# A change to a kernel

A Trainium2 kernel in raw Bass. Each change is traced through the code before it is run; then its result is given, and at the end why.

## The inputs

The reference program's inputs, by name, type and shape:

~~~text
x: float32 [4, 512, 128]
ctx_1024: float32 [4, 32, 128]
mask_BxSxS2_bf1: bool [4, 512, 32]
mask_BxS2_bf1: bool [4, 32]
mask_BxS2_ff1: float32 [4, 32]
L0_xattn_qkv_w: float32 [384, 128]
L0_xattn_qkv_b: float32 [384]
L0_xattn_sa_out_w: float32 [128, 128]
L0_xattn_sa_out_b: float32 [128]
L0_xattn_in_proj_w: float32 [384, 128]
L0_xattn_in_proj_b: float32 [384]
L0_xattn_mha_out_w: float32 [128, 128]
L0_xattn_mha_out_b: float32 [128]
L0_xattn_lin1_w: float32 [512, 128]
L0_xattn_lin1_b: float32 [512]
L0_xattn_lin2_w: float32 [128, 512]
L0_xattn_lin2_b: float32 [128]
L0_xattn_ln1_g: float32 [128]
L0_xattn_ln1_b: float32 [128]
L0_xattn_ln2_g: float32 [128]
L0_xattn_ln2_b: float32 [128]
L0_xattn_ln3_g: float32 [128]
L0_xattn_ln3_b: float32 [128]
L0_ffn_w_switch: float32 [128, 8]
L0_ffn_b_switch: float32 [8]
L0_ffn_w1: float32 [8, 128, 512]
L0_ffn_b1: float32 [8, 512]
L0_ffn_w2: float32 [8, 512, 128]
L0_ffn_b2: float32 [8, 128]
L1_xattn_Wq: float32 [128, 128]
L1_xattn_Wkv: float32 [128, 256]
L1_xattn_Wo: float32 [128, 128]
L1_ffn_slot_query: float32 [1, 16, 128]
L1_ffn_d_Wq: float32 [128, 128]
L1_ffn_d_Wk: float32 [128, 128]
L1_ffn_d_Wv: float32 [128, 128]
L1_ffn_d_Wo: float32 [128, 128]
L1_ffn_d_bq: float32 [128]
L1_ffn_d_bk: float32 [128]
L1_ffn_d_bv: float32 [128]
L1_ffn_d_bo: float32 [128]
L1_ffn_c_Wq: float32 [128, 128]
L1_ffn_c_Wk: float32 [128, 128]
L1_ffn_c_Wv: float32 [128, 128]
L1_ffn_c_Wo: float32 [128, 128]
L1_ffn_c_bq: float32 [128]
L1_ffn_c_bk: float32 [128]
L1_ffn_c_bv: float32 [128]
L1_ffn_c_bo: float32 [128]
L1_ffn_e_ln_g: float32 [16, 128]
L1_ffn_e_ln_b: float32 [16, 128]
L1_ffn_e_W1: float32 [16, 128, 512]
L1_ffn_e_b1: float32 [16, 512]
L1_ffn_e_Wg: float32 [16, 128, 512]
L1_ffn_e_bg: float32 [16, 512]
L1_ffn_e_W2: float32 [16, 512, 128]
L1_ffn_e_b2: float32 [16, 128]
L2_xattn_Wq: float32 [64, 128]
L2_xattn_Wk: float32 [64, 128]
L2_xattn_Wv: float32 [64, 128]
L2_xattn_Wout: float32 [128, 64]
L2_ffn_w_g: float32 [128, 8]
L2_ffn_c_fc: float32 [8, 128, 512]
L2_ffn_c_proj: float32 [8, 512, 128]
L3_xattn_wq: float32 [128, 128]
L3_xattn_bq: float32 [128]
L3_xattn_wk: float32 [128, 128]
L3_xattn_bk: float32 [128]
L3_xattn_wv: float32 [128, 128]
L3_xattn_bv: float32 [128]
L3_xattn_wo: float32 [128, 128]
L3_xattn_bo: float32 [128]
L3_ffn_router_w: float32 [8, 128]
L3_ffn_w1: float32 [8, 128, 256]
L3_ffn_b1: float32 [8, 256]
L3_ffn_w2: float32 [8, 256, 128]
L3_ffn_b2: float32 [8, 128]
~~~

## The kernel

This version passes the check below. Parts that the changes do not touch are left out, as marked.

~~~python
from contextlib import ExitStack
import numpy as np
import concourse.bass as bass
from concourse import mybir
ALU = mybir.AluOpType
ACT = mybir.ActivationFunctionType
AX = mybir.AxisListType
F32 = mybir.dt.float32
BF16 = mybir.dt.bfloat16
F32R = mybir.dt.float32r
U8 = mybir.dt.uint8
U32 = mybir.dt.uint32
P = 128
B = 4
S = 512
# ... lines 16 to 19 left out
SE = 16
# ... lines 21 to 27 left out
ATT = {
    "L0": dict(H=8, nk=NK, dh=16, scale=16 ** -0.5),
    "L1": dict(H=2, nk=NK, dh=64, scale=64 ** -0.5),
    "CB": dict(H=16, nk=SLOTS, dh=8, scale=8 ** -0.5),
    "L2": dict(H=1, nk=NK, dh=64, scale=64 ** -0.5),
    "L3": dict(H=16, nk=NK, dh=8, scale=8 ** -0.5),
}
for _a in ATT.values():
    _a["PD"] = _a["H"] * _a["dh"]
    _a["R"] = _a["H"] * _a["nk"]
    _a["RB"] = min(P, _a["R"])
    _a["G"] = _a["R"] // _a["RB"]
    _a["hb"] = _a["RB"] // _a["nk"]
# ... lines 41 to 43 left out
BY_DIM = ("L0", "CB", "L3")
BY_TOKEN = {"L0": (0, 1, 2, 3), "CB": (0, 1, 2, 3), "L3": (3,)}
def attention(n):
    a = ATT[n]
    return ([("score", n, u) for u in range(a["nu"])] + [("maxima", n)]
            + [("prob", n, g) for g in range(0, a["G"], a["at_once"])] + [("mix", n), ("turn", "mix" + n, D, None, None)])
def folded(n):
    return [("fscore", n), ("fsoft", n), ("turn", "soft", ATT[n]["H"], None, None), ("fout", n)]
def banks_used(q):
    return ATT[q[1]]["at_once"] if q[0] == "prob" else 1 if q[0] == "up" else 0
SEQ0 = [("stats", None, "x"), ("scale", "xn"), ("fuse",), ("turn", "xn", D, None, None), ("keys",), ("out", "L0so"),
        ("stats", "out", "r"), ("scale", "xn"), ("turn", "xn", D, "1", "mo"), ("heads",), ("project", "L0q"),
        *attention("L0"),
        ("out", "L0o"),
        ("stats", "out", "r"), ("scale", "xn"), ("turn", "xn", D, "2", "l2"), *[("up", f) for f in range(4)], ("down",),
        ("stats", "out", "r"), ("scale", "x3"), ("gain",), ("stats", "x3", "x"), ("scale", "xn"),
        ("turn", "xn", D, None, None), ("router", "wr0"),
        ("choose", "m0"), ("count", "m0"), ("place", "m0"), ("invert",)]
# ... lines 62 to 68 stand in the diff
SEQ3 = [("sum",), ("stats", "m2", "x"), ("scale", "xn"), ("turn", "xn", D, None, "L3"), ("project", "L3q"), *attention("L3"),
        ("out", "L3o"), ("stats", "out", "x"), ("scale", "xn"), ("turn", "xn", D, None, None), ("router", "wr3"), ("gap",), ("first",)]
AHEAD = 2 * B
LEAD = 6
# ... lines 73 to 81 left out
WHOLE_TURN = sum(q[0] == "turn" for q in SEQ0 + SEQ1 + SEQ2) - 1
LAST_TURN = sum(q[0] == "turn" for q in SEQ0 + SEQ1 + SEQ2 + SEQ3) - 1
TURNS_TO_SLOTS = sum(q[0] == "turn" for q in SEQ0 + SEQ1)
ALL_TURNS = [q[1] for q in SEQ0 + SEQ1 + SEQ2 + SEQ3 if q[0] == "turn"]
# ... lines 86 to 90 left out
def wavefront(make, seq, late=None):
    stages = [make[name](*how) if name in make else None for name, *how in seq]
# ... lines 93 to 99 left out
SQUARES = [("L0v", 128), ("L0so", 128), ("L0q", 128), ("L0k", 128), ("L0mv", 128), ("L0o", 128),
# ... lines 101 to 105 left out
           ("CBq", 128), ("CBk", 128), ("CBv", 128), ("CBo", 128),
# ... lines 107 to 121 left out
QK = SE // 4
# ... lines 123 to 125 left out
def slot_rows(a):
# ... lines 127 to 131 left out
def places(fields):
    at, out = 0, {}
# ... lines 134 to 172 left out
def build(nc, ins, out):
    ctx = ExitStack()
    with ctx:
# ... lines 176 to 211 left out
        SLOT_BUFS = 12
# ... lines 213 to 217 left out
        KB, KR, VB = {}, {}, {}
# ... lines 219 to 299 left out
        hrow = vr[:, 0, :]
        eb2 = sb("eb2", [P, D])
        oT = sb("oT", [P, B, SLOTS])
        flat = big[:, :, :, :].rearrange("p a b n -> p (a b n)")
# ... lines 304 to 310 stand in the diff
        xgT = flat[:, 1290:2570].rearrange("p (g n) -> p g n", g=2)
        xg_high = bigR[:, :, :, :].rearrange("p a b n -> p (a b n)")[:, 1290:2570].rearrange("p (g n) -> p g n", g=2)
        xg_low = xTR[:, :, :].rearrange("p a b -> p (a b)")[:, 0:1280].rearrange("p (g n) -> p g n", g=2)
        hid = flat[:, 2570:7690].rearrange("p (g f n) -> p g f n", g=2, f=4)
        yg0 = flat[:, 0:2048].rearrange("p (c d) -> p c d", c=B * C)
        yg = flat[:, 0:4096].rearrange("p (t k c d) -> p t k c d", t=B, k=2, c=C)
# ... lines 317 to 321 left out
        ps = [ctx.enter_context(nc.psum_tensor(f"ps{i}", [P, 512], F32)) for i in range(8)]
# ... lines 323 to 349 left out
        qR_ready = sem("qR_ready")
        proj_mm, proj_ready = sem("proj_mm"), sem("proj_ready")
        out_mm = sem("out_mm")
        kv_rep, k_mm, k_sb, v_mm, v_sb, kv_ready = (sem(n) for n in ("kv_rep", "k_mm", "k_sb", "v_mm", "v_sb", "kv_ready"))
# ... lines 354 to 366 left out
        kb_ready, kr_ready, b3_in, split = sem("kb_ready"), sem("kr_ready"), sem("b3_in"), sem("split")
# ... lines 368 to 370 left out
        slot_mm, slot_rows, slot_zero, e_h, e_silu, ey_use = (
            sem(n) for n in ("slot_mm", "slot_rows", "slot_zero", "e_h", "e_silu", "ey_use"))
# ... lines 373 to 379 left out
        def K(name):
            return con[:, slice(*CON_AT[name])]
        ident = K("ident")
        def bc(ap, shape, axes):
            for i in axes:
                ap = ap.unsqueeze(i)
            return ap.to_broadcast(shape)
# ... lines 387 to 389 left out
        KV = {"L0": 0, "CB": 1, "L3": 2}
# ... lines 391 to 394 left out
        def by_expert(ap):
            return ap.rearrange("p (k m) -> p k m", m=QT)[:, :, 0:P].rearrange("p k (j c) -> p k j c", c=32)[:, :, :, 0:B]
        def slot_cols(ap, order):
            return ap.rearrange(f"p (j k b) -> p {order}", j=4, b=B)
        def slot_unit(j):
            i, at = j // 3 % SLOT_BUFS, slice(512 * (j % 3), 512 * (j % 3) + 512)
# ... lines 401 to 436 left out
        def _(sp):
# ... lines 438 to 502 left out
            sp.dma_start(eb1, ins["eb1"]).then_inc(rows_eb_out, 16)
            sp.dma_start(ebg, ins["ebg"]).then_inc(rows_eb_out, 16)
# ... lines 505 to 516 left out
        def _(pe):
# ... lines 518 to 523 left out
            def turn(src, width, affine, fold):
# ... lines 525 to 529 left out
                def stage(t):
# ... lines 531 to 539 left out
                    if k == 0 and t == B - 1:
                        pe.wait_ge(k_sb, 1)
                        pe.wait_ge(v_sb, 1)
# ... lines 543 to 547 left out
            def project(name):
                k = n["turn"] - 1
                n["proj"] += 1
                w = wq[name]
                width = w.shape[1]
                def stage(t):
                    pe.wait_ge(xT_ready, turns(k, t))
                    mm(ps[2 * t + 1][0:width, :], w, xT[:, t, :], start=True, stop=True).then_inc(proj_mm, 1)
                return stage
# ... lines 557 to 574 left out
                def stage(t):
                    if f == 0:
                        pe.wait_ge(xT_ready, turns(k, t))
                        pe.wait_ge(ld_w2, 32)
                    if f >= 2:
                        pe.wait_ge(blk_sb[t], blk - 1)
                    mm(ps[2 * t + 1 - f % 2][:, :], W("L0l1")[:, cols(f)], xT[:, t, :], start=True, stop=True).then_inc(blk_mm[t], 1)
# ... lines 582 to 584 left out
                def stage(t):
                    pe.wait_ge(blk_sb[t], blk)
                    for c in range(C):
                        for f in range(4):
                            last = mm(ps[2 * t + 1][:, cols(c)], big[:, f, t, cols(c)], W("L0l2")[:, cols(f)], start=f == 0, stop=f == 3)
                    last.then_inc(out_mm, 1)
                return stage
            def score(name, u):
                a = ATT[name]
                R, H, cpu, PD = (a[i] for i in ("R", "H", "cpu", "PD"))
                proj, smax, n_att = n["proj"] - 1, n["smax"], n["att"]
# ... lines 596 to 602 stand in the diff
                            pe.wait_ge(set_up, 3)
                    if u >= 2:
                        pe.wait_ge(s_max[t], smax - 1)
                    for i in range(cpu):
                        o = ps[2 * t + u % 2][:, i * R:(i + 1) * R]
                        if name == "L3":
                            mm(o, row0_r[:, :].to_broadcast([P, P]), bc(m3r[:, t, :], [P, H, NK], [1]), start=True, stop=False)
                        last = mm(o, qR[0:PD, t, cols(u * cpu + i)], KR[name][0:PD, t, 0:R], start=name != "L3", stop=True)
                    last.then_inc(s_mm[t], 1)
                return stage
            def maxima(name):
                H, smax = ATT[name]["H"], n["smax"]
                def stage(t):
                    pe.wait_ge(s_max[t], smax)
                    for c in range(C):
                        last = nc.tensor.transpose(ps[2 * t][0:H, cols(c)], mx[:, C * t + c, 0:H], ident)
                    last.then_inc(m_turned, 1)
                n["att"] += 1
                return stage
            def prob(name, g0):
                a = ATT[name]
                RB, H, PD, m = (a[i] for i in ("RB", "H", "PD", "at_once"))
                att, blk = n["att"] - 1, n["blk"]
                n["blk"] += m
                rows = PD // a["G"]
                def stage(t):
# ... lines 629 to 634 left out
                    for g in range(g0, g0 + m):
                        mine = slice(rows * g, rows * (g + 1))
                        mm(o(g), KB[name][mine, t, g * RB:(g + 1) * RB], qT[mine, t, :], start=True, stop=False)
# ... lines 638 to 641 left out
            def mix(name):
# ... lines 643 to 649 left out
                def stage(t):
                    pe.wait_ge(kv_ready, KV[name] + 1)
# ... lines 652 to 672 left out
                def stage(t):
                    pe.wait_ge(xT_ready, turns(k, t))
                    pe.wait_ge(f_sb, 3)
                    for q in range(C):
                        c = 2 * (q % 2) + q // 2 if name == "L1" else q
                        last = mm(ps[2 * t + 1][:, R * q:R * (q + 1)], xT[:, t, cols(c)], KF[name][:, t, :], start=True, stop=True)
                    last.then_inc(s_mm[t], 1)
# ... lines 680 to 696 left out
                def stage(t):
                    pe.wait_ge(xT_ready, turns(k, t))
                    for c in range(C):
                        last = mm(ps[2 * t + 1][:, c * E:(c + 1) * E], xT[:, t, cols(c)], wr[name], start=True, stop=True)
                    last.then_inc(lg_mm, 1)
# ... lines 702 to 704 left out
                def stage(t):
                    pe.wait_ge(xT_ready, turns(k, t))
                    for c in range(C):
                        last = mm(ps[2 * t][:, cols(c)], xT[:, t, cols(c)], W("Dv"), start=True, stop=True)
                    last.then_inc(dv_mm, 1)
# ... lines 710 to 712 left out
                def stage(t):
                    if g == 0:
                        pe.wait_ge(proj_ready, 4 * proj + t + 1)
                    else:
                        pe.wait_ge(dv_sb, t + 1)
                    mm(ps[2 * t + 1 - g][:, :], qblk[:, 8 * g:8 * g + 8, :].rearrange("p h s -> p (h s)"), qT[:, t, :],
                       start=True, stop=True).then_inc(blk_mm[t], 1)
# ... lines 720 to 722 left out
                def stage(t):
                    for g in range(2):
                        pe.wait_ge(dnorm[t], g + 1)
                        for c in range(C):
                            last = nc.tensor.transpose(ps[2 * t + 1 - g][:, cols(c)], big[:, g, t, cols(c)], ident)
                        last.then_inc(dp_mm[t], 1)
                return stage
            def daverage():
                def stage(t):
                    pe.wait_ge(dp_sb[t], 2)
                    o = ps[2 * t][:, 0:2 * P]
                    for c in range(C):
                        last = mm(o, r[:, C * t + c, :], probs_T(t, c), start=c == 0, stop=c == C - 1)
                    last.then_inc(da_mm, 1)
# ... lines 737 to 754 left out
                def stage(t):
                    pe.wait_ge(idx_ready, t + 1)
                    pe.wait_ge(named_ready, t + 1)
                    for c in range(C * t, C * t + C):
                        last = mm(ps[1][:, 0:2 * E], rank_hot[:, c, :], named[:, c, :, :].rearrange("p a b -> p (a b)"),
                                  start=c == 0, stop=c == B * C - 1)
                    if t == B - 1:
                        last.then_inc(inv_mm, 1)
                return stage
            def fuse():
                def stage(t):
                    if t == 0:
                        pe.wait_ge(ld_vo, 16)
                        pe.wait_ge(ld_c, 32)
                        mm(ps[7][:, 0:D], W("L0v"), W("L0so"), start=True, stop=True)
                        mm(ps[7][:, D:2 * D], V("L0bv").to_broadcast([P, P]), W("L0so"), start=True, stop=True).then_inc(fuse_mm, 1)
                return stage
            def keys():
                def stage(t):
                    if t == 0:
                        pe.wait_ge(ld_w, 16)
                        pe.wait_ge(fused, 2)
                        prepare("L0", keys_in)
                return stage
            def sum_fetched():
                def stage(t):
                    pe.wait_ge(back[t], 16 * 2)
                    for c in range(C):
                        for q in range(2):
                            last = mm(ps[2 * t][:, cols(c)], diagonal(B * C * q + C * t + c), yg[:, t, q, c, :], start=q == 0, stop=q == 1)
                    last.then_inc(out_mm, 1)
                return stage
            make = dict(sum=sum_fetched, turn=turn, project=project, fuse=fuse, keys=keys, out=out_tokens, up=up, down=down, score=score, maxima=maxima, prob=prob,
                        mix=mix, fscore=fscore, fsoft=fsoft, fout=fout, router=router, values=values, dscore=dscore, dturn=dturn,
                        daverage=daverage, count=count, invert=invert, scale=scale)
# ... lines 790 to 804 stand in the diff
                for i, (w, m) in enumerate((("L1k", P), ("L1v", P), ("L2k", 64), ("L2v", 64))):
                    last = mm(ps[0][0:m, cols(i)], W(w), keys_in, start=True, stop=True)
                last.then_inc(f_mm, 1)
                pe.wait_ge(f_sb, 1)
# ... lines 809 to 862 left out
            def placed(name, k, loaded, bias, prepares):
                a = PLACED[name]
                nb, gb, eg, N = a["nb"], a["gb"], a["eg"], a["N"]
# ... lines 866 to 894 left out
                def hidden(i, between=None):
                    g, e = i // eg, i + a["whole"]
                    pe.wait_ge(gT_s, g0 + g + 1)
                    at = (i % eg) * a["cap"]
# ... lines 899 to 955 left out
                def stage(t):
                    pe.wait_ge(x_low, t + 1)
                    pe.wait_ge(lg_read, t + 1)
                    if t == 0:
                        pe.wait_ge(split, 16)
                    for f in range(2):
                        mix_product(0, t, f, ps[2 * t + f][:, :])
                    mix_units.append(n["h"])
                return stage
            make["first"] = first
            def mixture(w, F, loaded, bias):
# ... lines 967 to 986 left out
                def gates_turned():
                    pe.wait_ge(gate_ready, 1)
                    pe.wait_ge(y_used, 3)
                    nc.tensor.transpose(ps[6][:, 0:P], gate[:, :, :].rearrange("p a b -> p (a b)"), ident).then_inc(gT_mm, 1)
# ... lines 991 to 1002 left out
                for i in range(E * B):
# ... lines 1004 to 1007 left out
                    outputs(i)
                    if i == B - 1:
                        gates_turned()
# ... lines 1011 to 1018 stand in the diff
                def unit(j):
                    q = j // 3
                    if j % 3 == 0:
                        pe.wait_ge(ld_e[q % SLOT_BUFS], 48 * (q // SLOT_BUFS + 1))
                    return slot_unit(j)
                quad = lambda j: slice(32 * j, 32 * j + 32)
                for i in range(2 * SE):
                    k, gated, j = i // 8, i // 4 % 2, i % 4
                    e = 4 * k + j
                    last = mm(ps[3 + gated][quad(j), :], hTm[:, quad(e)], unit(i), start=k == 0, stop=k == QK - 1)
                    if i == 2 * SE - 1:
                        last.then_inc(slot_mm, 1)
                    elif i % 3 == 2:
                        last.then_inc(ey_use, 1)
                pe.wait_ge(slot_rows, 3)
                for f in range(4):
                    last = nc.tensor.transpose(ps[6][:, cols(f)], uu[:, cols(f)], ident)
                last.then_inc(slot_mm, 1)
                pe.wait_ge(slot_rows, 4)
                for k in range(QK):
                    w = [unit(2 * SE + 4 * k + j) for j in range(4)]
                    for f in range(4):
                        for j in range(4):
                            last = mm(ps[5][quad(j), 0:D], uTm[:, f, quad(4 * k + j)], w[j][:, cols(f)],
                                      start=k == 0 and f == 0, stop=k == QK - 1 and f == 3)
                    last.then_inc(ey_use, 1)
                pe.wait_ge(slot_rows, 5)
                nc.tensor.transpose(ps[7][:, 0:P], orow[:, :], ident).then_inc(slot_mm, 1)
                pe.wait_ge(slot_rows, 6)
                prepare("CB", oT[:, :, :].rearrange("p b s -> p (b s)"))
            wavefront(make, SEQ0)
# ... lines 1050 to 1052 left out
            wavefront(make, SEQ1)
            slot_experts()
            wavefront(make, SEQ2)
            placed("m2", 1, ld_m2, None, ["L3"])
            keep_busy(ps[2], BUSY_RETURN)
            wavefront(make, SEQ3)
            mixture(w3, 256, ld_m3, b2_blocks)
        @block.scalar
        def _(act):
            A = nc.scalar.activation
            n = dict(turn=0, proj=0, blk=0, h=0, moe=0, norm=0, scale=0, smax=0, soft=0)
            def turn(src, width, affine, fold):
                k = n["turn"]
                n["turn"] += 1
                def stage(t):
# ... lines 1068 to 1070 left out
                    if affine:
                        A(xT[:, t, :], ps[2 * t][:, :], ACT.Identity, bias=V("b" + affine), scale=V("g" + affine)).then_inc(xT_ready, 1)
                    elif src == "soft":
                        A(big[:, 0, t, 256:256 + P * width], ps[2 * t][:, 0:P * width], ACT.Identity).then_inc(xT_ready, 1)
                    else:
                        A(xT[:, t, :], ps[2 * t][:, :], ACT.Identity).then_inc(xT_ready, 1)
                        if k == LAST_TURN:
                            A(qTR[:, t, :], ps[2 * t][:, :], ACT.Identity).then_inc(x_high, 1)
                return stage
            def project(name):
# ... lines 1081 to 1083 left out
                def stage(t):
                    act.wait_ge(proj_mm, 4 * k + t + 1)
                    A(qT[:, t, :], ps[2 * t + 1][:, :], ACT.Identity, bias=V(bias) if bias else 0.0).then_inc(proj_ready, 1)
                    if name in ("L0q", "CBq", "L3q"):
                        A(qR[:, t, :], ps[2 * t + 1][:, :], ACT.Identity,
                          bias=V(bias) if bias else 0.0).then_inc(qR_ready, 1)
                return stage
            def prob(name, g0):
# ... lines 1092 to 1095 left out
                def stage(t):
                    if name == "L3":
                        act.wait_ge(set_up, 3)
                    bias = m3c[:, t:t + 1] if name == "L3" else 0.0
                    for g in range(g0, g0 + m):
                        act.wait_ge(blk_mm[t], blk + g - g0 + 1)
                        A(big[0:RB, g, t, :], ps[2 * t + 1 - g % 2][0:RB, :], ACT.Exp, bias=bias, scale=a["scale"]).then_inc(blk_sb[t], 1)
                return stage
            def fsoft(name):
                smax, f = n["smax"], n["soft"]
                n["soft"] += 1
                def stage(t):
                    act.wait_ge(s_max[t], smax)
                    A(soft(name, t), soft(name, t), ACT.Exp, scale=ATT[name]["scale"]).then_inc(f_exp, 1)
# ... lines 1110 to 1112 left out
            def up(f):
                blk = n["blk"]
                n["blk"] += 1
                def stage(t):
                    act.wait_ge(blk_mm[t], blk + 1)
                    A(big[:, f, t, :], ps[2 * t + 1 - f % 2][:, :], ACT.Relu, bias=V("L0bl1", f)).then_inc(blk_sb[t], 1)
                return stage
            def dscore(g):
                blk = n["blk"]
                n["blk"] += 1
                def stage(t):
                    act.wait_ge(dmax[t], g + 1)
                    A(big[:, g, t, :], ps[2 * t + 1 - g][:, :], ACT.Exp, bias=dm[:, t, g:g + 1],
                      scale=ATT["CB"]["scale"], accum_out=dsum[:, t, g:g + 1]).then_inc(blk_sb[t], 1)
                return stage
            def dturn():
                def stage(t):
                    for g in range(2):
                        act.wait_ge(dp_mm[t], g + 1)
                        A(big[:, 2 + g, t, :], ps[2 * t + 1 - g][:, :], ACT.Identity).then_inc(dp_sb[t], 1)
# ... lines 1133 to 1136 left out
            def scale(where):
# ... lines 1138 to 1141 left out
                def stage(t):
                    act.wait_ge(nm_ready, 4 * k + t + 1)
                    for c in range(C * t + C - ACT_SHARE, C * t + C):
                        last = A(dst[:, c, 0:D], src[:, c, :], ACT.Identity, bias=negmean[:, c:c + 1], scale=rstd[:, c:c + 1])
                    last.then_inc(tok_act, 1)
# ... lines 1147 to 1161 stand in the diff
                n["moe"] += 1
            def whole_high():
                for t in range(B):
                    act.wait_ge(xT_ready, turns(WHOLE_TURN, t))
                    A(qTR[:, t, :], xT[:, t, :], ACT.Identity).then_inc(x_high, 1)
            def whole_expert(fn):
                for t in range(B):
                    if t >= 2:
                        act.wait_ge(gy_mm, done0["whole"] + t - 1)
                    for f in range(4):
                        act.wait_ge(h_mm, n["h"] + 1)
                        A(hid[:, t % 2, f, 0:S], ps[2 + f][:, :], fn).then_inc(h_act, 1)
                        n["h"] += 1
            def placed(name, k, fn, bias):
                a = PLACED[name]
                for i in range(a["n"]):
                    e = i + a["whole"]
                    if name == "m2" and i == 2:
                        round_keys("L3")
                    if i >= 2 or name == "m2":
                        act.wait_ge(gy_mm, done0[name] + (a["steps"] * (i - 1) if i else -1))
                    for f in range(4):
                        for j in range(a["pieces"]):
                            u = n["h"] - units0[name]
                            act.wait_ge(h_mm, n["h"] + 1)
                            A(hid[:, i % 2, f, j * a["N"]:(j + 1) * a["N"]], ps[2 + u % 4][:, 0:a["N"]], fn,
                              bias=V(bias, e * 4 + f) if bias else 0.0).then_inc(h_act, 1)
                            n["h"] += 1
            def mix_unit(e, t, f):
                act.wait_ge(h_mm, n["h"] + 1)
                bank = ps[2 * t + f] if e == 0 else ps[(2 * (e * B + t) + f) % 6]
                A(big[:, 2 * (e % 2) + f, t, :], bank[:, :], ACT.Gelu, bias=V("m3b1", 2 * e + f)).then_inc(h_act, 1)
                n["h"] += 1
            def first():
                def stage(t):
                    for f in range(2):
                        mix_unit(0, t, f)
                return stage
            make["first"] = first
            def mixture():
                for i in range(B, E * B):
                    if i == LEAD + B - 1:
                        act.wait_ge(gT_mm, 1)
                        A(gateT, ps[6][:, 0:P], ACT.Identity).then_inc(gT_sb, 1)
# ... lines 1206 to 1212 left out
            act.wait_ge(minus_half, 1)
            A(early[:, :], half[:, 0:1], ACT.Identity)
            act.wait_ge(ld_c, 32)
# ... lines 1216 to 1221 stand in the diff
            A(eg, gg, ACT.Silu).then_inc(e_silu, 1)
            round_keys("CB")
            wavefront(make, SEQ2)
# ... lines 1225 to 1228 left out
            wavefront(make, SEQ3)
# ... lines 1230 to 1232 left out
        def _(dve):
            v = nc.vector
            n = dict(chain=0, out=0, smax=0, att=0, lg=0, norm=0, fold=0, two=0, mix=0, soft=0)
# ... lines 1236 to 1242 left out
            def stats(added, dst):
                n["norm"] += 1
                fold, out_k = n["fold"], n["out"]
# ... lines 1246 to 1248 left out
                def stage(t):
                    tt = chunks(t)
                    if fold:
                        dve.wait_ge(res_ready, 4 * (fold - 1) + t + 1)
# ... lines 1253 to 1303 left out
            def score(name, u):
                a = ATT[name]
                R, H, cpu = (a[i] for i in ("R", "H", "cpu"))
                n["smax"] += 1
                smax = n["smax"]
                def stage(t):
                    dve.wait_ge(s_mm[t], smax)
                    c0 = C * t + u * cpu
                    src = ps[2 * t + u % 2][:, 0:cpu * R].rearrange("p (c h k) -> p c h k", c=cpu, h=H)
                    v.tensor_reduce(mx[:, c0:c0 + cpu, 0:H], src, AX.X, ALU.max).then_inc(s_max[t], 1)
                return stage
            def maxima(name):
                H, att = ATT[name]["H"], n["att"]
                n["att"] += 1
                def stage(t):
                    dve.wait_ge(m_turned, 4 * att + t + 1)
                    v.tensor_copy(mT[0:H, t, :], ps[2 * t][0:H, :]).then_inc(mT_ready, 1)
                return stage
            def fscore(name):
                n["smax"] += 1
                smax, H = n["smax"], ATT[name]["H"]
                def stage(t):
# ... lines 1326 to 1331 left out
                    v.tensor_tensor(soft(name, t), soft(name, t), bc(top, [P, C, H, NK], [3]), ALU.subtract).then_inc(s_max[t], 1)
                return stage
            def fsoft(name):
                f, H = n["soft"], ATT[name]["H"]
                n["soft"] += 1
                def stage(t):
                    dve.wait_ge(f_exp, 4 * f + t + 1)
                    total = rs[:, chunks(t), 0:H]
                    link(v.tensor_reduce(total, soft(name, t), AX.X, ALU.add))
                    link(v.reciprocal(total, total))
                    v.tensor_tensor(soft(name, t), soft(name, t), bc(total, [P, C, H, NK], [3]), ALU.mult).then_inc(tok_ready, 1)
                return stage
            def mix(name):
                att, k = n["att"] - 1, n["mix"]
                n["mix"] += 1
                fold = n["fold"]
                G, hb, dh, H = (ATT[name][i] for i in ("G", "hb", "dh", "H"))
                turn_k = MIX_TURN[name]
                def by_token(t):
                    if name == "L0":
                        dve.wait_ge(res_ready, 4 * (fold - 1) + t + 1)
# ... lines 1353 to 1387 left out
                def stage(t):
                    dve.wait_ge(dv_mm, t + 1)
                    v.tensor_copy(r[:, chunks(t), :], ps[2 * t][:, :].rearrange("p (c d) -> p c d", c=C)).then_inc(dv_sb, 1)
                return stage
            def dscore(g):
                blk = dblk0 + g
                def stage(t):
                    dve.wait_ge(blk_mm[t], blk + 1)
                    link(v.tensor_reduce(dm[:, t, g:g + 1], ps[2 * t + 1 - g][:, :], AX.X, ALU.max))
                    v.tensor_scalar(dm[:, t, g:g + 1], dm[:, t, g:g + 1], -ATT["CB"]["scale"], None, ALU.mult).then_inc(dmax[t], 1)
# ... lines 1398 to 1400 left out
                def stage(t):
                    for g in range(2):
                        dve.wait_ge(blk_sb[t], dblk0 + g + 1)
                        link(v.reciprocal(drs[:, t, g:g + 1], dsum[:, t, g:g + 1]))
                        v.tensor_scalar(big[:, g, t, :], big[:, g, t, :], drs[:, t, g:g + 1], None, ALU.mult).then_inc(dnorm[t], 1)
# ... lines 1406 to 1417 left out
            def first_largest(src, dst, kk):
# ... lines 1419 to 1421 left out
                link(v.tensor_tensor(gt[:, kk, :], gt[:, kk, :], bc(K("first"), [P, m, E], [1]), ALU.mult))
                link(v.tensor_reduce(gs[:, kk], gt[:, kk, :], AX.X, ALU.max))
                v.tensor_tensor(dst, gt[:, kk, :], bc(gs[:, kk], [P, m, E], [2]), ALU.is_equal).then_inc(oh_ready, 1)
            def places(counted, kk, capacity, base):
# ... lines 1426 to 1429 left out
                link(v.tensor_tensor(g, counted, bc(K(base), [P, m, E], [1]), ALU.add))
# ... lines 1431 to 1434 left out
                def stage(t):
                    first_largest(lg[:, chunks(t), :], oh[:, chunks(t), :], chunks(t))
# ... lines 1437 to 1460 left out
            def prepared(name):
                a = ATT[name]
                k = KV[name]
# ... lines 1464 to 1470 stand in the diff
                    v.tensor_scalar(o, i_, V(b), None, ALU.add).then_inc(k_sb, 1)
                else:
                    v.tensor_copy(o, i_).then_inc(k_sb, 1)
                dve.wait_ge(v_mm, k + 1)
                RB, PD = a["RB"], a["PD"]
                o = vr[0:RB, :, 0:PD]
                i_ = ps[vb_][0:RB, 0:B * PD].rearrange("p (b d) -> p b d", b=B)
                b = {"L0": "L0mvb", "L3": "L3vb", "CB": "CBvb"}.get(name)
                if b:
                    v.tensor_tensor(o, i_, bc(ROW(b)[0:RB, :], [RB, B, PD], [1]), ALU.add).then_inc(v_sb, 1)
                else:
                    v.tensor_copy(o, i_).then_inc(v_sb, 1)
            def fuse():
                def stage(t):
                    if t == 0:
                        dve.wait_ge(fuse_mm, 1)
                        v.tensor_tensor(W("L0v"), ps[7][:, 0:D], ident, ALU.add).then_inc(fused, 1)
                        dve.wait_ge(ld_r0, 16)
                        v.tensor_tensor(ROW("so_b"), ROW("so_b"), ps[7][:, D:2 * D], ALU.add).then_inc(fused, 1)
                return stage
            def keys():
                def stage(t):
                    if t == 0:
                        dve.wait_ge(ld_r, 32)
                        prepared("L0")
# ... lines 1496 to 1502 stand in the diff
                        v.tensor_copy(tri[:, :], K("tri"))
                        v.tensor_copy(ones[:, :], K("ones"))
                return stage
            make = dict(choose=choose, place=place, stats=stats, scale=scale, turn=turn, score=score, maxima=maxima, fscore=fscore, fsoft=fsoft, router=router,
                        values=values, dscore=dscore, dnorm=normed, daverage=daverage, mix=mix, fuse=fuse, keys=keys, heads=heads)
            def fold_keys():
# ... lines 1509 to 1513 left out
                for c in range(2):
                    v.tensor_tensor(vf_t["L1"][:, :, c, :, :], bc(part(1, P), [P, B, 2, NK], [2]),
                                    bc(K("L1_dim"), [P, B, 2, NK], [1, 3]), ALU.mult)
# ... lines 1517 to 1522 left out
            def folded_values():
                dve.wait_ge(f_mm, 3)
                v.tensor_copy(VF["L1"][:, :, :], ps[3][:, :].rearrange("p (b d) -> p b d", b=B))
                for c in range(2):
                    i = v.tensor_scalar(VF["L2"][:, :, D * c:D * c + D], ps[4][:, :].rearrange("p (b d) -> p b d", b=B),
                                        K("parity")[:, c:c + 1], None, ALU.mult)
                i.then_inc(f_sb, 1)
            def slot_queries():
                dve.wait_ge(dq_mm, 1)
                link(v.tensor_scalar(dqT[:, :], ps[2][:, 0:SLOTS], V("Dbq"), None, ALU.add))
                v.tensor_tensor(qblk[:, :, :], bc(dqT[:, :], [P, SE, SLOTS], [1]), bc(K("CB_dim"), [P, SE, SLOTS], [2]),
                                ALU.mult).then_inc(qblk_ready, 1)
            def set_masks():
# ... lines 1536 to 1541 left out
                v.tensor_copy(row0_r[:, :], ident[:, 0:1])
                v.tensor_scalar(m3r[:, :, :], mask3[:, :, :], -1.0, 1e4 / ATT["L3"]["scale"], ALU.add, ALU.mult).then_inc(set_up, 1)
# ... lines 1544 to 1556 left out
            def evacuate(name, k):
                a = PLACED[name]
                nb_, gb_, eg = a["nb"], a["gb"], a["eg"]
                g0 = 0 if name == "m0" else PLACED["m0"]["groups"]
                def group(g):
                    dve.wait_ge(gT_m, g0 + g + 1)
                    if g >= 2:
                        dve.wait_ge(h_mm, units0[name] + 4 * a["pieces"] * eg * (g - 1))
# ... lines 1565 to 1573 left out
                    if name == "m2":
                        number = xg[:, g % 2, 0:gb_ * (D + 1)].rearrange("p (b d) -> p b d", d=D + 1)[:, :, D]
                        at = 40 + (a["whole"] + g) * gb_
# ... lines 1577 to 1627 left out
            wavefront(make, SEQ0, "mix")
# ... lines 1629 to 1638 left out
            wavefront(make, SEQ1)
            dve.wait_ge(slot_mm, 1)
# ... lines 1641 to 1644 left out
            dve.wait_ge(o_rstd, 1)
            link(v.tensor_scalar(hrow, orow[:, :], mv[:, 0, 0:1], rstd[:, 0:1], ALU.subtract, ALU.mult))
            link(v.tensor_tensor(hrow, hrow, lng[:, :], ALU.mult))
            v.tensor_tensor(hrow, hrow, lnb[:, :], ALU.add).then_inc(slot_rows, 1)
            dve.wait_ge(slot_mm, 2)
            dve.wait_ge(slot_zero, 1)
            v.tensor_copy(by_expert(hTm), slot_cols(ps[1][:, 0:P], "k j b")[:, 0:QK, :, :]).then_inc(slot_rows, 1)
            dve.wait_ge(slot_mm, 3)
            dve.wait_ge(rows_eb_out, EB_IN)
            v.tensor_tensor(uu, ps[3][:, :], eb1, ALU.add).then_inc(e_h, 1)
            v.tensor_tensor(gg, ps[4][:, :], ebg, ALU.add).then_inc(e_h, 1)
            dve.wait_ge(e_silu, 2)
            v.tensor_tensor(uu, eu, eg, ALU.mult).then_inc(slot_rows, 1)
            dve.wait_ge(slot_mm, 4)
            dve.wait_ge(slot_zero, 2)
            for f in range(4):
                i = v.tensor_copy(by_expert(uTm[:, f, :]), slot_cols(ps[6][:, cols(f)], "k j b")[:, 0:QK, :, :])
            i.then_inc(slot_rows, 1)
            dve.wait_ge(ey_use, EY_ALL)
            link(v.tensor_tensor(orow[:, :], orow[:, :], ps[5][:, 0:D], ALU.add))
            v.tensor_tensor(orow[:, :], orow[:, :], eb2[:, :], ALU.add).then_inc(slot_rows, 1)
            dve.wait_ge(slot_mm, 5)
            v.tensor_copy(oT[:, :, :].rearrange("p b (k j) -> p b k j", j=4),
                          slot_cols(ps[7][:, 0:P], "b k j")[:, :, 0:QK, :]).then_inc(slot_rows, 1)
            prepared("CB")
            wavefront(make, SEQ2, "mix")
# ... lines 1671 to 1722 left out
        def _(pool):
            g_ = nc.gpsimd
            heads_in = keys_in.rearrange("p (b k) -> p b k", b=B)
            n = dict(norm=0, chain=0, turn=0, scale=0)
            residual = []
# ... lines 1728 to 1731 left out
            def rstd_of(rows, t, width, done):
                tt = slice(C * t, C * t + width)
                link(g_.tensor_scalar(rstd[0:rows, tt], mv[0:rows, tt, 1], EPS, None, ALU.add))
                g_.tensor_tensor(rstd[0:rows, tt], rstd[0:rows, tt], half[0:rows, 0:width], ALU.pow).then_inc(done, 1)
            def stats(added, dst):
                n["norm"] += 1
                k = n["norm"]
                def stage(t):
# ... lines 1740 to 1742 left out
                    g_.tensor_scalar(rstd[:, tt], mv[:, tt, 1], EPS, None, ALU.add).then_inc(pool_chain, 1)
                    g_.tensor_scalar(negmean[:, tt], mv[:, tt, 0], -1.0, None, ALU.mult)
                    pool.wait_ge(pool_chain, n["chain"])
                    g_.tensor_tensor(rstd[:, tt], rstd[:, tt], half[:, :], ALU.pow).then_inc(rstd_ready[t], 1)
                    pool.wait_ge(rstd_ready[t], k)
                    g_.tensor_tensor(negmean[:, tt], negmean[:, tt], rstd[:, tt], ALU.mult).then_inc(nm_ready, 1)
# ... lines 1749 to 1773 left out
            def gain():
                k = n["scale"] - 1
                def stage(t):
                    pool.wait_ge(x3_dve, t + 1)
                    pool.wait_ge(tok_act, 4 * k + t + 1)
                    tt = slice(C * t, C * t + C)
                    g_.tensor_tensor(xn[:, tt, :], xn[:, tt, :], bc(ROW("g3"), [P, C, D], [1]), ALU.mult).then_inc(x3_gain, 1)
                return stage
            def up(f):
# ... lines 1783 to 1786 left out
                def stage(t):
                    tt = slice(C * t, C * t + C)
                    g_.tensor_tensor(x[:, tt, :], x[:, tt, :], bc(ROW("b3"), [P, C, D], [1]), ALU.add).then_inc(b3_in, 1)
# ... lines 1790 to 1794 left out
                def stage(t):
                    if t == 0:
                        pool.wait_ge(loaded, 32 * E)
                    for e in (2 * t, 2 * t + 1):
                        link(g_.tensor_copy(w1_high[mix][:, e, :], w[:, e, 0:width]))
                        g_.tensor_tensor(w1_low[mix][:, e, :], w[:, e, 0:width], w1_high[mix][:, e, :].bitcast(F32),
                                         ALU.subtract).then_inc(split, 1)
                return stage
            def router(name):
                if name != "wr3":
                    return None
                def stage(t):
                    pool.wait_ge(x_high, B + t + 1)
                    g_.tensor_tensor(xnR[:, t, :], xT[:, t, :], qTR[:, t, :].bitcast(F32), ALU.subtract).then_inc(x_low, 1)
                return stage
            def choose(name):
                def stage(t):
                    pool.wait_ge(oh_ready, t + 1)
                    tt = slice(C * t, C * t + C)
                    g_.tensor_tensor(named[:, tt, :, :], bc(oh[:, tt, :], [P, C, 2, E], [2]),
                                     bc(K("pair")[:, 2 * C * t:2 * C * t + 2 * C].rearrange("p (c j) -> p c j", j=2), [P, C, 2, E], [3]),
                                     ALU.mult).then_inc(named_ready, 1)
                return stage if name == "m0" else None
            def gather():
                pool.wait_ge(rows_ready, 1)
                pool.wait_ge(rows_eb_out, 16 * B)
                for e in range(E):
                    g_.indirect_dma_start(out=xg0[:, e, :], out_offset=None, in_=row_d,
# ... lines 1823 to 1826 left out
            def send(name, j):
                g_.indirect_dma_start(out=tok_d[name], out_offset=bass.IndirectOffsetOnAxis(ap=to_slot[:, j:j + 1], axis=0),
# ... lines 1829 to 1834 left out
                def stage(t):
                    if t == 0:
                        pool.wait_ge(cleared, 48)
                    pool.wait_ge(idx_ready, 4 * k + t + 1)
                    for c in range(C * t, C * t + C):
                        send(name, c)
                return stage
            def repeat(name, keys):
                a = ATT[name]
                k = KV[name]
                if k >= 1:
                    pool.wait_ge(v_mm, k)
                g_.tensor_copy(rep[:, :, 0:a["RB"]].rearrange("p b (h k) -> p b h k", h=a["hb"]),
                               bc(keys, [P, B, a["hb"], a["nk"]], [2])).then_inc(kv_rep, 1)
            def keys_by_heads(name):
                a = ATT[name]
                k = KV[name]
# ... lines 1852 to 1861 stand in the diff
                PD, H, RB, G, dh = (a[i] for i in ("PD", "H", "RB", "G", "dh"))
                pool.wait_ge(v_sb, k + 1)
                sel = K(name + "_sel")[0:RB, :]
                over = lambda ap: ap.rearrange("p b (g h d) -> p (b g) h d", h=a["hb"], d=dh)
                if name == "L3":
                    link(g_.tensor_tensor(over(VB[name]), over(vr[:, :, :]), bc(sel, [P, B * G, a["hb"], dh], [1, 3]), ALU.mult))
                    for b in BY_TOKEN["L3"]:
                        g_.tensor_copy(VZ[name][:, VZ_AT[name](b), :, 0:32], VB[name][:, b, :].rearrange("p (g n) -> p g n", g=G))
                else:
                    for b in range(B):
                        g_.tensor_tensor(VZ[name][:, b, :, 0:a["hb"] * dh].rearrange("p g (h d) -> p g h d", h=a["hb"]),
                                         vr[:, b, :].rearrange("p (g h d) -> p g h d", g=G, h=a["hb"]), bc(sel, [P, G, a["hb"], dh], [1, 3]), ALU.mult)
                nz = VZ[name].shape[1]
                g_.tensor_copy(VZ[name][:, :, :, a["hb"] * dh:], bc(sel, [P, nz, G, a["hb"]], [1, 1])).then_inc(kv_ready, 1)
            def by_heads(name):
# ... lines 1877 to 1889 stand in the diff
                a = PLACED[name]
                for i in range(a["n"]):
                    for b in range(a["nb"]):
                        pool.wait_ge(gy_sb, done0[name] + i * a["nb"] + b + 1)
                        at = (40 if seen else 0) + (i + a["whole"]) * a["nb"] + b
                        g_.indirect_dma_start(out=res_d[name], out_offset=bass.IndirectOffsetOnAxis(ap=dest[:, at:at + 1], axis=0),
                                              in_=ysb[:, i % 2, cols(b)], in_offset=None, bounds_check=a["ranks"] * B * S - 1,
                                              oob_is_err=False).then_inc(gy_st[i % 2], 16)
            g_.memset(zero[:, 0:D], 0.0)
            g_.memset(zero[:, D:D + 1], SKIP).then_inc(zeroed, 1)
            g_.memset(attT[:, :], 0.0).then_inc(zeroed, 1)
            g_.memset(half[:, :], -0.5).then_inc(minus_half, 1)
            pool.wait_ge(minus_half, 1)
            pool.wait_ge(ld_c, 32)
            repeat("L0", heads_in)
            wavefront(make, SEQ0)
            gather()
            deliver("m0", 0)
            wavefront(make, SEQ1)
            pool.wait_ge(turned, turns(TURNS_TO_SLOTS - 1, B - 1))
            g_.memset(hTm[:, :], 0.0).then_inc(slot_zero, 1)
            pool.wait_ge(o_var, 1)
            rstd_of(P, 0, 1, o_rstd)
            pool.wait_ge(slot_rows, 1)
            g_.memset(uTm[:, :, :], 0.0).then_inc(slot_zero, 1)
            pool.wait_ge(slot_rows, 6)
            repeat("CB", oT[:, :, :])
            by_heads("CB")
            repeat("L3", heads_in)
            wavefront(make, SEQ2)
# ... lines 1920 to 1923 left out
            by_heads("L3")
            deliver("m2", 1)
            wavefront(make, SEQ3)
# ... lines 1927 to 1991 left out
~~~

## The check

Each version is built for the chip and then run in the instruction-level simulator with its race detector on. The run must end, and the outputs must be finite and agree with the reference within bounds. A version can fail by a data race, a semaphore race, a deadlock, NaN or inf, wrong values, a read of memory that it has not written, or a refusal by the build. The simulator fills memory that was never written with NaN and refuses most reads of bytes that still belong to an earlier tile.

## Change 1, to the kernel above

~~~diff
--- before.py
+++ after.py
@@ -62,7 +62,7 @@
 SEQ1 = [("stats", "m0", "x"), ("scale", "xn"), ("turn", "xn", D, None, None), *folded("L1"),
         ("stats", "out2", "x"), ("scale", "xn"), ("turn", "xn", D, None, "CB"), ("project", "Dk"), ("values",),
         ("dscore", 0), ("dscore", 1), ("dnorm",), ("dturn",), ("daverage",)]
-SEQ2 = [("project", "CBq"), *attention("CB"), ("out", "CBo"),
+SEQ2 = [*attention("CB"), ("out", "CBo"),
         ("stats", "out", "x"), ("scale", "xn"), ("turn", "xn", D, None, None), *folded("L2"),
         ("stats", "out2", "x"), ("scale", "xs"), ("turn", "xs", D, None, None), ("router", "wr2"),
         ("choose", "m2"), ("count", "m2"), ("place", "m2")]
@@ -304,7 +304,7 @@
         neg_in = flat[0:16, 0:NEG_N]
         hTm = xn[:, 0:8, :].rearrange("p a b -> p (a b)")[:, 0:QK * QT]
         uTm = flat[:, 0:4 * QK * QT].rearrange("p (f n) -> p f n", f=4)
-        uu, gg, eu, eg, eb1, ebg = (flat[:, 4096 + 512 * j:4608 + 512 * j] for j in range(6))
+        uu, gg, eu, eg, eb1, ebg = (flat[:, at:at + 512] for at in (4096, 4608, 5120, 5632, 2560, 3072))
         xg0 = flat[:, 0:E * D].rearrange("p (b d) -> p b d", d=D)
         found = gt[:, 0:2, :].rearrange("p a b -> p (a b)")
         xg = flat[:, 0:1290].rearrange("p (g n) -> p g n", g=2)
@@ -596,7 +596,10 @@
                 n["smax"] += 1
                 def stage(t):
                     if u == 0:
-                        pe.wait_ge(kr_ready, KV[name] + 1)
+                        pe.wait_ge(kr_ready, B * KV[name] + t + 1)
+                        if name == "CB" and t == B - 1:
+                            pe.wait_ge(k_sb, KV[name] + 1)
+                            pe.wait_ge(v_sb, KV[name] + 1)
                         pe.wait_ge(proj_ready, 4 * proj + t + 1)
                         pe.wait_ge(qR_ready, 4 * n_att + t + 1)
                         if name == "L3":
@@ -790,15 +793,18 @@
             def prepare(name, keys):
                 a = ATT[name]
                 k = KV[name]
-                pe.wait_ge(kv_rep, k + 1)
-                kb_, vb_ = (6, 7) if name == "L0" else (0, 1)
+                if name != "CB":
+                    pe.wait_ge(kv_rep, k + 1)
+                kb_, vb_ = (0, 1) if name == "L3" else (6, 7)
                 mm(ps[kb_][0:a["PD"], 0:B * a["nk"]], W(name + "k"), keys, start=True, stop=True).then_inc(k_mm, 1)
+                if name == "CB":
+                    pe.wait_ge(kv_rep, k + 1)
                 wv = W("L0mv") if name == "L0" else W(name + "v")
                 for b in range(B):
                     last = mm(ps[vb_][0:a["RB"], b * a["PD"]:(b + 1) * a["PD"]], rep[:, b, 0:a["RB"]], wv,
                               start=True, stop=True)
                 last.then_inc(v_mm, 1)
-                if name != "L0":
+                if name == "L3":
                     pe.wait_ge(k_sb, k + 1)
                     pe.wait_ge(v_sb, k + 1)
             def fold_weights():
@@ -1011,8 +1017,12 @@
                     if i != B and i + LEAD < E * B:
                         units.append(hidden(i + LEAD))
             def slot_experts():
+                queries = project("CBq")
+                queries(0)
                 pe.wait_ge(att_ready, B)
                 mm(ps[0][:, 0:D], attT[:, :], W("Do"), start=True, stop=True).then_inc(slot_mm, 1)
+                for t in range(1, B):
+                    queries(t)
                 pe.wait_ge(slot_rows, 1)
                 nc.tensor.transpose(ps[1][:, 0:P], hrow, ident).then_inc(slot_mm, 1)
                 pe.wait_ge(slot_rows, 2)
@@ -1147,15 +1157,20 @@
                 return stage
             def round_keys(name):
                 a = ATT[name]
-                act.wait_ge(kb_ready, KV[name] + 1)
-                A(KR[name][0:a["PD"], :, :], KB[name][0:a["PD"], :, :], ACT.Identity).then_inc(kr_ready, 1)
-            def heads():
+                if name == "CB":
+                    for t in range(B):
+                        act.wait_ge(kb_ready, B * KV[name] + t + 1)
+                        A(KR[name][0:a["PD"], t, :], KB[name][0:a["PD"], t, :], ACT.Identity).then_inc(kr_ready, 1)
+                    return
+                act.wait_ge(kb_ready, B * KV[name] + B)
+                A(KR[name][0:a["PD"], :, :], KB[name][0:a["PD"], :, :], ACT.Identity).then_inc(kr_ready, B)
+            def keys():
                 def stage(t):
                     if t == B - 1:
                         round_keys("L0")
                 return stage
             make = dict(stats=stats, scale=scale, turn=turn, project=project, prob=prob, up=up, dscore=dscore, dturn=dturn, score=counted, fscore=counted, fsoft=fsoft)
-            make["heads"] = heads
+            make["keys"] = keys
             def chances():
                 act.wait_ge(gate_e, n["moe"] + 1)
                 A(ga[:, :, :], ga[:, :, :], ACT.Exp).then_inc(gate_ep, 1)
@@ -1216,6 +1231,9 @@
             wavefront(make, SEQ0)
             placed("m0", 0, ACT.Relu, "m0b1")
             wavefront(make, SEQ1)
+            queries = project("CBq")
+            for t in range(B):
+                queries(t)
             act.wait_ge(e_h, 1)
             A(eu, uu, ACT.Silu).then_inc(e_silu, 1)
             act.wait_ge(e_h, 2)
@@ -1464,7 +1482,7 @@
                 dve.wait_ge(k_mm, k + 1)
                 if k >= 1:
                     dve.wait_ge(kv_ready, k)
-                kb_, vb_ = (6, 7) if name == "L0" else (0, 1)
+                kb_, vb_ = (0, 1) if name == "L3" else (6, 7)
                 o, i_ = kts[0:a["PD"], 0:B * a["nk"]], ps[kb_][0:a["PD"], 0:B * a["nk"]]
                 b = {"L0": "L0bk", "L3": "L3bk", "CB": "CBbk"}.get(name)
                 if b:
@@ -1496,7 +1514,7 @@
                 return stage
             def heads():
                 def stage(t):
-                    if t == B - 1:
+                    if t == 1:
                         v.memset(neg[:, :].bitcast(F32), 0.0).then_inc(set_up, 1)
                         dve.wait_ge(set_up, 1)
                         v.tensor_copy(neg[0:16, :], neg_in).then_inc(set_up, 1)
@@ -1852,10 +1870,9 @@
                 PD, H, nk = (a[i] for i in ("PD", "H", "nk"))
                 pool.wait_ge(k_sb, k + 1)
                 for b in range(B):
-                    i = g_.tensor_tensor(KB[name][0:PD, b, :].rearrange("p (h k) -> p h k", h=H),
+                    g_.tensor_tensor(KB[name][0:PD, b, :].rearrange("p (h k) -> p h k", h=H),
                                      bc(kts[0:PD, b * nk:(b + 1) * nk], [PD, H, nk], [1]),
-                                     bc(K(name + "_dim")[0:PD, :], [PD, H, nk], [2]), ALU.mult)
-                i.then_inc(kb_ready, 1)
+                                     bc(K(name + "_dim")[0:PD, :], [PD, H, nk], [2]), ALU.mult).then_inc(kb_ready, 1)
             def values_by_heads(name):
                 a = ATT[name]
                 k = KV[name]
@@ -1877,13 +1894,18 @@
                 keys_by_heads(name)
                 values_by_heads(name)
             def heads():
-                return residual.pop()
+                fold = residual.pop()
+                def stage(t):
+                    if t == 0:
+                        values_by_heads("L0")
+                    fold(t)
+                return stage
             def project(name):
                 return residual.pop() if name in ("Dk", "L3q") else None
             def keys():
                 def stage(t):
                     if t == 0:
-                        by_heads("L0")
+                        keys_by_heads("L0")
                 return stage
             make = dict(keys=keys, heads=heads, project=project, gain=gain, choose=choose, place=place, stats=stats, scale=scale, turn=turn, up=up, maxima=maxima, router=router)
             def deliver(name, seen):
~~~

### Trace

1. The hunks, in order.
 - SEQ2 loses `("project", "CBq")`.
 - `eb1` and `ebg` move from flat columns 6144 and 6656 to 2560 and 3072.
 - PE `score` waits `kr_ready` at `B * KV[name] + t + 1`, and for CB at t=3 also `k_sb` and `v_sb`.
 - PE `prepare`: CB uses banks 6 and 7, its key product goes ahead of `kv_rep`, and the closing waits stay only for L3.
 - PE `slot_experts` runs `queries(0)`, then the `Do` product, then `queries(1..3)`, writing banks 1, 3, 5, 7.
 - ACT `round_keys`: per token for CB, `+B` for the others. L0's call moves from `heads` to `keys`.
 - ACT runs the four CBq evacuations before `e_h`.
 - DVE `prepared`: banks as in `prepare`. DVE `heads`: masks at t=1.
 - Pool: `kb_ready` once per token. L0's value half moves to `heads`.

2. Counts for `kb_ready` and `kr_ready`. KV is L0 0, CB 1, L3 2. Pool adds 4 to `kb_ready` per attention: 4, 8, 12. ACT waits 4 for L0, 5 to 8 for CB, and `B * 2 + B` = 12 for L3. `kr_ready` ends at 4, then 5, 6, 7, 8, then 12. PE waits t+1 for L0, 5..8 for CB, 9..12 for L3. Each CB increment follows that token's `KR[name][..., t, :]` write, and the ScalarE queue is strict FIFO, so value 5+t names token t. The counts agree.

3. Proj counters. PE `project("CBq")` is made after SEQ1, so `k = n["turn"] - 1` is the same CB turn as at the head of SEQ2. L0q takes 0, Dk 1, CBq 2. `proj_mm` reaches 9..12. `score("CB")` reads `n["proj"] - 1` = 2 and waits `proj_ready` 9..12. `qR_ready` counts L0q then CBq: 5..8, against `4 * n_att + t + 1` with n_att=1. Pool returns a stage only for Dk and L3q, so `residual` is not touched. The counts close.

4. Does ACT overwrite `qT` while `dscore` still reads it? `dscore` on PE reads `qT[:, t, :]`. ACT writes it after `proj_mm`, whose matmul is later on PE than every `dscore`, and matmuls complete in program order. Closed.

5. `eb1` at 2560..3071 is big index a=1, t=1, and `ebg` at 3072..3583 is a=1, t=2. Could `uTm` reach it? The `quad(4 * k + j)` columns run to 512 per f, and with QT=132 `uTm` spans 4·4·132 = 2112 columns, below 2560. The line defining QT is left out, though `by_expert` and `quad` agree at a pitch of 132. The last PE readers of a=1 are the g=1 transposes of `dturn`, before `daverage`. The SP wait before the loads is among left-out lines, so whether it covers token 2 stays undecided.

6. L0 start. PE `prepare("L0")` does not wait `k_sb`/`v_sb` at its end. That branch already excluded L0, so nothing is lost there. Pool `keys_by_heads("L0")` waits `k_sb` 1, fed by DVE `prepared("L0")` at t=0. ACT waits `kb_ready` 4 at `keys` t=3. `values_by_heads("L0")` waits `v_sb` 1 later and feeds `kv_ready` 1, which `mix` waits on. No cycle appears.

7. CB keys on banks 6 and 7. Bank 6 held the `uu` transposes, read by DVE before `slot_rows` 4. Bank 7 held the `orow` transpose, read before `slot_rows` 6, which PE waits on before `prepare("CB")`. Score u=0 at t=3 writes bank 6 and u=1 writes bank 7 later. The new `k_sb` 2 and `v_sb` 2 waits at t=3, u=0 cover DVE's reads. Closed.

8. Bank 1 when `queries(0)` writes it. `dturn` g=0 used bank 1 and ACT read it before `dp_sb[0]`. `daverage` on PE waited `dp_sb[t]` 2. The write is safe, and the same reasoning covers banks 3, 5, 7.

9. Who reads bank 1 after `queries(0)`? ACT twice: `A(qT[:, t, :], ps[2 * t + 1][:, :], ...)` and `A(qR[:, t, :], ps[2 * t + 1][:, :], ...)`. Next PE writer of bank 1: `nc.tensor.transpose(ps[1][:, 0:P], hrow, ident)`. The waits between on PE, beside the `xT_ready` waits of `queries(1..3)`, which PE has already passed for Dk, are `att_ready` B and `slot_rows` 1. Does either imply the ACT reads are over?
 - `att_ready` follows DVE's handling of `daverage`, which never waited for CBq.
 - `slot_rows` 1 comes from DVE's `hrow` add. Behind it stand `o_rstd` (Pool), `o_var` and `slot_mm` 1. `slot_mm` 1 is the PE `Do` product.
 No printed link passes through ACT's CBq work. DVE lines 1641 to 1644 are left out, but the diff does not touch them. In the passing code CBq ran in SEQ2, after all the slot work, so a wait there for CBq's `proj_ready` or `qR_ready` count would have hung it. The reads and the transpose are unordered.

10. Bank 3: `queries(1)` writes it and ACT reads it twice. PE then waits `slot_rows` 1 and 2 and `ld_e`, and writes `mm(ps[3 + gated][quad(j), :], ...)` with gated=0 at i=0. `slot_rows` 2 is DVE's copy of `ps[1]` into `hTm`, after `slot_mm` 2 and `slot_zero` 1. `slot_zero` 1 is a Pool memset behind `turned`. None goes through ACT's CBq reads either. The same gap stands on bank 3.

11. DVE's copy from `ps[1][:, 0:P]` into `hTm` can also coincide with ACT's late reads of bank 1. The Trainium skill's PSUM page says two engines on the same bank and quadrant at once raise a collision, reads included, and asks for a semaphore by bank.

12. Banks 5 and 7. PE's next write to bank 5 is after `slot_rows` 3 and 4. `slot_rows` 3 follows DVE's `e_silu` 2, which ACT gives after its queries in its FIFO queue. So banks 5 and 7 are ordered. This chain starts only after the bank 1 and bank 3 writes, since `e_h` needs `slot_mm` 3. It does not rescue those.

13. Could time alone hide it? ACT's two reads per token are short against the norm chain through DVE and Pool, so the values would probably be right. Time is not an ordering, and a detector that looks for an ordering between accesses finds none on any schedule.

14. Weighing. The semaphore counts agree and no cycle was found. The `eb1` load is undecided by unseen lines. The certain fault is PE overwriting bank 1, then bank 3, with nothing ordering ACT's CBq reads before it. The forecast is a data race at the `hrow` transpose, unless the detector accepts distance in time.

Verdict before the run: it fails with a data race (chance of passing: 16 in 100).

### Result

The version failed with a data race.

~~~text
PsumBankConflict: PSUM bank conflict (core 0): PE WRITE(ps1) and the earlier Activation READ(ps1) both use PSUM bank 1, partitions 0-31, and nothing orders them: the earlier instruction is Activation instruction #183 and engine PE is only synchronized with Activation instructions through #181.
Prior Instruction I-3483 : ACT Activation out=[dt.float32r@bigR_set+6144:[[8192, 128], [1, 512]]] in=[dt.float32@ps1_set:[[512, 128], [1, 512]], dt.float32@col_set+12:[[210, 128], [1, 1]], 1, 0] func=ActivationFunctionType.Identity  update:S[qR_ready]++1
Current Instruction I-1103 :  PE Matmult wait:S[slot_rows]>=1 out=[dt.float32@ps1_set:[[512, 128], [1, 128]]] in=[dt.float32@con_set:[[550, 128], [1, 128]], dt.float32@vr_set:[[512, 128], [1, 128]]] start_tensor_calc=True stop_tensor_calc=True is_transpose=True tile_size=(128, 128) tile_position=(0, 0)  update:S[slot_mm]++1
~~~

## Trying a fix

Step 9 found this: Activation #183 is the `qR` read of `ps1`, and PE at `slot_rows` 1 knows Activation only through #181. PE needs `qR_ready` 8 before the `hrow` transpose; that count also closes step 10's gap on bank 3.

~~~diff
--- before.py
+++ after.py
@@ -1025,4 +1025,5 @@
                     queries(t)
                 pe.wait_ge(slot_rows, 1)
+                pe.wait_ge(qR_ready, 2 * B)
                 nc.tensor.transpose(ps[1][:, 0:P], hrow, ident).then_inc(slot_mm, 1)
                 pe.wait_ge(slot_rows, 2)
~~~

L0q brings `qR_ready` to 4 and CBq to 8, each increment following both reads of its bank in ScalarE's queue. The four CBq products precede the wait, and ACT needs nothing from the slot work for them, so no cycle arises. L3's increments come after it. The remaining risk is the moved `eb1` and `ebg` loads, whose SP wait stands in left-out lines, and later faults in the CB key path that the first race hid. Chance of passing: 82 in 100.

The patched version passed the check.

The run confirms that ordering ACT's CBq reads before the `hrow` transpose clears the race; it was not run on a chip. "PE needs `qR_ready` 8" overstates it: 5 covers bank 1 there, and 6 before the `ps[3 + gated]` products covers bank 3. The patch cures the fault but over-orders: the transpose now also waits for the evacuations of tokens 1 to 3. The count 5 before the transpose was not run, and bank 3's share was not tested alone.

## Why change 1 failed

The rule stands on the Trainium skill's PSUM page: accesses by two engines to one bank and quadrant need an order, reads included. In the passing kernel CBq ran in SEQ2, after the slot work, and the CB `score` stages waited for its evacuations before reusing those banks.

On a chip, an overlap would raise `PSUM_COLLISION` and could spoil the read. Whether timing brings the two together was not run.

The trace in hindsight. Steps 9 and 10 hold and decide the case: step 9 for bank 1, which the message names, and step 10 for bank 3, a second instance that no run showed alone. Steps 5 and 9 leaned on left-out lines: the SP wait before `eb1`, the value of QT, and DVE's part between `slot_mm` 1 and `o_rstd`. The patched version keeps the `eb1` and `ebg` moves and passes, so that doubt closes for the simulator.

To carry over. When a matmul stage is hoisted ahead of other PE work, list the accesses to its PSUM banks by any engine that now stand just before it, or between its new place and its old one. Check that a chain of waits, or PE's own order between two of its matmuls (different row tiles of one tiling mode apart), puts each earlier access before the stage's write, and that a chain of waits puts the evacuating engine's last read before each later one.
